# A change to a kernel

A Trainium2 kernel in raw Bass. Each change is traced through the code before it is run; then its result is given, and at the end why.

## The inputs

From the reference program:

~~~python
kernel_name = 'mk_seq_postln_d2_jaxref_r8_989a82'
~~~

The reference program's inputs, by name, type and shape:

~~~text
L0_attn_hidden_states: float32 [4, 512, 256]
L0_attn_Wq: float32 [256, 128]
L0_attn_Wk: float32 [256, 128]
L0_attn_Wv: float32 [256, 256]
L0_attn_Wgk1: float32 [256, 16]
L0_attn_Wgk2: float32 [16, 128]
L0_attn_bgk2: float32 [128]
L0_attn_Wg: float32 [256, 256]
L0_attn_g_norm_weight: float32 [64]
L0_attn_Wo: float32 [256, 256]
L0_ffn_router_w: float32 [256, 8]
L0_ffn_w_gate: float32 [8, 256, 128]
L0_ffn_w_up: float32 [8, 256, 128]
L0_ffn_w_down: float32 [8, 128, 256]
L0_ffn_sw_gate: float32 [256, 256]
L0_ffn_sw_up: float32 [256, 256]
L0_ffn_sw_down: float32 [256, 256]
L1_attn_in_proj_w: float32 [1288, 256]
L1_attn_conv_w: float32 [768, 1, 4]
L1_attn_conv_b: float32 [768]
L1_attn_A_log: float32 [8]
L1_attn_D: float32 [8]
L1_attn_dt_bias: float32 [8]
L1_attn_norm_w: float32 [512]
L1_attn_out_proj_w: float32 [256, 512]
L1_ffn_w_gate: float32 [1024, 256]
L1_ffn_w_up: float32 [1024, 256]
L1_ffn_w_down: float32 [256, 1024]
~~~

## The kernel

This version passes the check below. Parts that the changes do not touch are left out, as marked.

~~~python
import concourse.bass as bass
from concourse import mybir
from contextlib import ExitStack
F32 = mybir.dt.float32
F32R = mybir.dt.float32r
ALU = mybir.AluOpType
ACT = mybir.ActivationFunctionType
AX = mybir.AxisListType
P = 128
D = 256
DC = D // P
BATCH, SEQ = 4, 512
TILES = SEQ // P
EPS = 1e-05
class Phase(ExitStack):
# ... lines 16 to 19 left out
    def semaphore(self, name):
        self.semaphores.append(self.nc.alloc_semaphore(name))
        return self.semaphores[-1]
# ... lines 23 to 25 left out
class Signal:
    def __init__(self, nc, ctx, name, per):
        self.sem, self.per = ctx.semaphore(name), per
    def at(self, b, j):
        assert j > -self.per or (j == -self.per and self.per == 0) or j + self.per >= 1, (j, self.per)
        return (b + 1) * self.per + j
# ... lines 32 to 36 left out
        self.engine, self.steps, self.b, self.n = engine, steps, b, 0
# ... lines 38 to 47 left out
class NextWeights:
    def __init__(self, nc, ctx, name, source, parts, factors=None):
# ... lines 50 to 52 left out
        self.stage = ctx.enter_context(nc.sbuf_tensor(name + "_stage", [P, self.quarter], F32))
        self.arrived, self.hi_done, self.lo_done, self.scaled = (
            Signal(nc, ctx, f"{name}_{n}", k) for n, k in (("arrived", 16), ("hi_done", 1), ("lo_done", 2), ("scaled", 1)))
        self.factors, self.factors_in = factors, ctx.semaphore(name + "_factors_in")
        if factors is not None:
            self.f = ctx.enter_context(nc.sbuf_tensor(name + "_f", [P, BATCH], F32))
# ... lines 59 to 82 left out
class Following:
    def __init__(self, nc, ctx, *wanted):
        self.weights = [NextWeights(nc, ctx, *w) for w in wanted]
# ... lines 86 to 110 left out
def gla_layer(nc, mem, dram, following):
    HEADS, DK, DV = 4, 32, 64
# ... lines 113 to 117 left out
    with Phase(nc) as ctx:
        def sb(name, shape, dt=F32):
            return ctx.enter_context(nc.sbuf_tensor("gla_" + name, shape, dt))
        def sig(name, per):
            return Signal(nc, ctx, "gla_" + name, per)
        x, ident = mem["x"], mem["ident"]
        nxt = Following(nc, ctx, *following)
# ... lines 125 to 132 left out
        xs = [sb("x_hi", [P, DC, SEQ], F32R), sb("x_lo", [P, DC, SEQ], F32R)]
# ... lines 134 to 151 left out
        ps = ctx.enter_context(nc.psum_tensor("gla_ps", [P, 8, 512], F32))
# ... lines 153 to 155 left out
        in_qk, in_w, in_const, in_tokens = (ctx.semaphore("gla_" + n) for n in ("in_qk", "in_w", "in_const", "in_tokens"))
        stats_seen = ctx.semaphore("gla_stats_seen")
        consts, wgk_ps, w_scaled, w_hi, w_lo = (
            ctx.semaphore("gla_" + n) for n in ("consts", "wgk_ps", "w_scaled", "w_hi", "w_lo"))
# ... lines 160 to 164 left out
        x_lo, zc_v, dm_v, qf_v, kf_v, kl_v = (sig(n, 1) for n in ("x_lo", "zc_v", "dm_v", "qf_v", "kf_v", "kl_v"))
# ... lines 166 to 176 left out
        def tile(b, half, u):
            return (b, half, u) if u < TILES else (b + 1, 1 - half, u - TILES)
        block = ctx.enter_context(nc.Block())
        @block.sync
        def _(sp):
# ... lines 182 to 202 left out
            def next_x(n, source):
                sp.wait_ge(x_lo.sem, x_lo.at(n, 0))
# ... lines 205 to 213 left out
        def _(pool):
            prime(pool, ql_p, qb_lo, rstd_p, ogn_p, rs_p)
            nxt.prime_pool(pool)
            pool.memset(ident[:, :], 0.0).then_inc(consts, 1)
            pool.memset(tri[:, :], 1.0).then_inc(consts, 1)
            pool.memset(headmask[:, :], 1.0).then_inc(consts, 1)
            pool.memset(statemask[:, :], 1.0).then_inc(consts, 1)
            pool.memset(ones[:, :], 1.0).then_inc(consts, 1)
            pool.memset(minus_half[:, :], -0.5).then_inc(consts, 1)
            pool.memset(x[:, BATCH * TILES:, :], 0.0)
            pool.wait_ge(consts, 6)
            pool.affine_select(out=ident[:, :], in_=ident[:, :], compare_op=ALU.not_equal, fill=1.0, base=0,
                               pattern=[[-1, P]], channel_multiplier=1).then_inc(consts, 1)
            pool.affine_select(out=tri[:, :], in_=tri[:, :], compare_op=ALU.is_ge, fill=0.0, base=0,
                               pattern=[[1, P]], channel_multiplier=-1).then_inc(consts, 1)
            pool.affine_select(out=headmask[:, :], in_=headmask[:, :], compare_op=ALU.is_ge, fill=0.0, base=0,
                               pattern=[[-DK, HEADS]], channel_multiplier=1).then_inc(consts, 1)
            sm = statemask[:, :].rearrange("p (h e) -> p h e", h=HEADS)
            pool.affine_select(out=sm, in_=sm, compare_op=ALU.is_ge, fill=0.0, base=0,
                               pattern=[[-DK, HEADS], [0, DV]], channel_multiplier=1).then_inc(consts, 1)
            pool.wait_ge(consts, 10)
            pool.affine_select(out=headmask[:, :], in_=headmask[:, :], compare_op=ALU.is_ge, fill=0.0, base=DK - 1,
                               pattern=[[DK, HEADS]], channel_multiplier=-1).then_inc(consts, 1)
            pool.affine_select(out=sm, in_=sm, compare_op=ALU.is_ge, fill=0.0, base=DK - 1,
                               pattern=[[DK, HEADS], [0, DV]], channel_multiplier=-1).then_inc(consts, 1)
            pool.wait_ge(consts, 12)
# ... lines 240 to 273 left out
        def _(act):
            prime(act, x_hi, gate_act, e_ready, qk_act, vg_sb, gs_sb, kt_sb, sq_sb, ot_hi)
            nxt.prime_act(act)
            act.wait_ge(in_x.sem, in_x.at(0, 16))
            act.activation(xs[0][:, :, :], xT[:, :, :], ACT.Copy).then_inc(x_hi.sem, 1)
            act.wait_ge(w_scaled, 1)
            act.wait_ge(in_qk, 16 * QK_PARTS)
            act.activation(w[0][:, 0:W_VG], stage[:, 0:W_VG], ACT.Copy).then_inc(w_hi, 1)
            act.wait_ge(w_scaled, 2)
            act.activation(w[0][:, W_VG:], stage[:, W_VG:], ACT.Copy).then_inc(w_hi, 1)
            def split_x(n):
# ... lines 285 to 296 stand in the diff
                act.wait_ge(dm_v.sem, dm_v.at(n, 1))
                act.wait_ge(kf_v.sem, kf_v.at(n, 0))
                c4 = cum[:, :].rearrange("p (t i) -> p t i", t=TILES)
                act.activation(e_pos[:, :], dm[:, :], ACT.Exp, scale=1.0 / GATE)
                act.activation(e_mid[:, :], c4[:, :, MID], ACT.Exp, scale=1.0 / GATE)
                act.activation(e_all[:, half, :], c4[:, :, P - 1], ACT.Exp, scale=1.0 / GATE)
                act.activation(e_neg[:, :], dm[:, :], ACT.Exp, scale=-1.0 / GATE).then_inc(e_ready.sem, 1)
            def queries_keys(n, half):
                act.wait_ge(qf_v.sem, qf_v.at(n, 1))
                act.activation(q_hi[:, half, :].bitcast(F32R), qf[:, :], ACT.Copy).then_inc(qk_act.sem, 1)
# ... lines 307 to 315 left out
                    last = act.activation(q_dec[:, half, tok], qf[:, tok], ACT.Copy, scale=e_mid[:, t:t + 1])
                last.then_inc(qk_act.sem, 1)
            def values_out(n, half, t):
                act.wait_ge(v_ps.sem, v_ps.at(n, t + 1))
                act.activation(vg[half][:, t, :], VG[t % 2], ACT.Copy).then_inc(vg_sb.sem, 1)
            def gates(n, half, pair):
                act.wait_ge(vg_sb.sem, vg_sb.at(n, 2 * pair + 2))
                g = vg[half][:, 2 * pair:2 * pair + 2, V:2 * V]
                act.activation(g, g, ACT.Silu).then_inc(gs_sb.sem, 1)
            def keys_to_tokens(n, u):
# ... lines 326 to 332 stand in the diff
            decays(0, 0)
            queries_keys(0, 0)
            values_out(0, 0, 2)
            values_out(0, 0, 3)
            split_x(1)
            decayed(0, 0)
            keys_to_tokens(0, 0)
            gates(0, 0, 0)
            gates(0, 0, 1)
            def body(b, half):
                chain = Chain(act, gate_act, b + 1)
                for t in range(TILES):
                    n, _, u = tile(b, half, t + 1)
                    act.wait_ge(o_ps.sem, o_ps.at(b, t + 1))
                    act.wait_ge(ve_v.sem, ve_v.at(b, t))
                    act.activation(sq[:, :], O, ACT.Square).then_inc(sq_sb.sem, 1)
# ... lines 349 to 355 stand in the diff
                        queries_keys(b + 1, 1 - half)
                        values_out(b + 1, 1 - half, 0)
                    elif t == 3:
                        values_out(b + 1, 1 - half, 2)
                    act.wait_ge(t_ps.sem, t_ps.at(b, t + 1))
                    act.activation(oT[0][:, t % 2, :, :], T.rearrange("p (c i) -> p c i", c=V // P),
                                   ACT.Copy).then_inc(ot_hi.sem, 1)
                    if t == 0:
                        gate_log(b + 1, chain)
                    elif t == 1:
                        decays(b + 1, 1 - half)
                    elif t == 2:
# ... lines 368 to 370 left out
                    elif t == 3:
# ... lines 372 to 376 left out
        def _(dve):
            prime(dve, x_lo, zc_v, dm_v, qf_v, kf_v, kl_v, qb_hi, am_v, s_v, og_v, ve_v, ot_lo, res_v, var_v, x_out,
# ... lines 379 to 382 left out
            dve.tensor_tensor(xs[1][:, :, :], xT[:, :, :], xs[0][:, :, :].bitcast(F32), ALU.subtract).then_inc(x_lo.sem, 1)
# ... lines 384 to 392 left out
            dve.wait_ge(consts, 12)
            def split_x(n):
                dve.wait_ge(x_hi.sem, x_hi.at(n, 1))
                dve.tensor_tensor(xs[1][:, :, :], xT[:, :, :], xs[0][:, :, :].bitcast(F32),
                                  ALU.subtract).then_inc(x_lo.sem, 1)
# ... lines 398 to 424 left out
            def spread_hi(n, half, u):
                dve.wait_ge(qk_act.sem, qk_act.at(n, 1))
                dve.wait_ge(a_ps.sem, a_ps.at(n, u - 1))
                dve.tensor_tensor(qb[0][:, u % 2, :, :],
                                  q_hi[:, half, u * P:(u + 1) * P].unsqueeze(1).to_broadcast([P, HEADS, P]),
                                  headmask[:, :].unsqueeze(2).to_broadcast([P, HEADS, P]), ALU.mult).then_inc(qb_hi.sem, 1)
# ... lines 431 to 440 left out
            spread_hi(0, 0, 0)
            spread_hi(0, 0, 1)
            masked(0, 0)
            def body(b, half):
                chain = Chain(dve, tile_step, b)
                for t in range(TILES):
# ... lines 447 to 451 left out
                    dve.tensor_scalar(ve[:, :], ms[:, :], 1.0 / DV, EPS, ALU.mult, ALU.add).then_inc(ve_v.sem, 1)
                    dve.wait_ge(gs_sb.sem, gs_sb.at(b, t // 2 + 1))
                    dve.wait_ge(ogn_p.sem, ogn_p.at(b, t - 1))
                    dve.tensor_tensor(og[:, t % 2, :], O, vg[half][:, t, V:2 * V], ALU.mult).then_inc(og_v.sem, 1)
                    if t < TILES - 1:
                        dve.wait_ge(s_ps.sem, s_ps.at(b, t + 1))
                        if t == 0:
                            dve.tensor_tensor(state[:, :], PST, statemask[:, :], ALU.mult).then_inc(s_v.sem, 1)
                        else:
                            chain.link(dve.tensor_tensor(s_new[:, :], PST, statemask[:, :], ALU.mult))
# ... lines 462 to 467 stand in the diff
                        queries_keys(b + 1)
                    dve.wait_ge(ot_hi.sem, ot_hi.at(b, t + 1))
                    dve.tensor_tensor(oT[1][:, t % 2, :, :], T.rearrange("p (c i) -> p c i", c=V // P),
                                      oT[0][:, t % 2, :, :].bitcast(F32), ALU.subtract).then_inc(ot_lo.sem, 1)
                    if t == 1:
# ... lines 473 to 478 stand in the diff
                    dve.wait_ge(res_v.sem, res_v.at(b, t + 1))
                    chain.link(dve.bn_stats(stats[:, :], res[:, t % 2, :]))
                    dve.sem_inc(stats_seen, 1)
# ... lines 482 to 488 stand in the diff
                split_x(b + 2)
                chain.close()
            each_pair(dve, body)
        @block.tensor
        def _(pe):
            prime(pe, q_ps, k_ps, z_ps, v_ps, a_ps, kt_ps, o_ps, s_ps, t_ps, y_ps)
            pe.wait_ge(in_const, 16 * C_PARTS)
            for c in range(DC):
                last = pe.matmul(ps[:, 0, c * P:(c + 1) * P], wgk1T[:, c * P:(c + 1) * P], wgk2[:, :], start=True, stop=True)
            last.then_inc(wgk_ps, 1)
            pe.wait_ge(w_lo, 1)
            pe.wait_ge(consts, 12)
            def project(n, out, o, done, used):
                pe.wait_ge(x_lo.sem, x_lo.at(n, 1))
# ... lines 503 to 540 left out
            def body(b, half):
                for t in range(TILES):
# ... lines 543 to 567 left out
                    elif t == 1:
# ... lines 569 to 581 left out
                    elif t > 1:
# ... lines 583 to 594 left out
def ffn_layer(nc, mem, dram, name, experts, shared, w, following, out=None):
    PLANES, GROUPS = shared + experts, experts + 1
# ... lines 597 to 600 left out
    with Phase(nc) as ctx:
        def sb(n, shape, dt=F32):
            return ctx.enter_context(nc.sbuf_tensor(f"{name}_{n}", shape, dt))
        def sig(n, per):
            return Signal(nc, ctx, f"{name}_{n}", per)
        x, ident = mem["x"], mem["ident"]
        nxt = Following(nc, ctx, *following)
        x_tok = sb("x_tok", [P, TILES, D])
        xs = [sb("x_hi", [P, 2, DC, SEQ], F32R), sb("x_lo", [P, 2, DC, SEQ], F32R)]
# ... lines 610 to 615 left out
        if experts:
# ... lines 617 to 622 left out
            first, second = sb("first", [P, TILES, experts]), sb("second", [P, TILES, experts])
            combine = sb("combine", [P, 2, TILES, experts])
        ps = ctx.enter_context(nc.psum_tensor(f"{name}_ps", [P, 8, 512], F32))
# ... lines 626 to 629 left out
        consts, ready, absorbed, in_small, stored = (ctx.semaphore(f"{name}_{n}")
                                                     for n in ("consts", "ready", "absorbed", "in_small", "stored"))
        xt_ps, gu_ps, dn_ps = sig("xt_ps", DC), sig("gu_ps", PLANES), sig("dn_ps", GROUPS)
        x_copy, x_hi, hs_act, h_hi = sig("x_copy", 1), sig("x_hi", DC), sig("hs_act", PLANES), sig("h_hi", PLANES)
        x_lo, hf_v, h_lo, acc_v = sig("x_lo", DC), sig("hf_v", PLANES), sig("h_lo", PLANES), sig("acc_v", GROUPS)
# ... lines 635 to 640 left out
        block = ctx.enter_context(nc.Block())
        @block.sync
        def _(sp):
            if experts:
                sp.dma_start(router[:, :, :], dram["router"].rearrange("(c p) e -> p c e", p=P)).then_inc(in_small, 16)
# ... lines 646 to 654 left out
        def _(pool):
            prime(pool, rs_p)
            nxt.prime_pool(pool)
            pool.memset(minus_half[:, :], -0.5).then_inc(consts, 1)
            if experts:
                pool.iota(iota[:, :], [[1, experts]], base=0, channel_multiplier=0,
                          allow_small_or_imprecise_dtypes=True).then_inc(consts, 1)
            pool.wait_ge(consts, 1)
# ... lines 663 to 676 left out
        def _(act):
# ... lines 678 to 688 left out
            def route(b):
# ... lines 690 to 692 left out
                act.activation(ratio[:, :], gap[:, :], ACT.Exp).then_inc(ratio_act.sem, 1)
# ... lines 694 to 723 left out
        def _(dve):
            prime(dve, x_lo, hf_v, h_lo, acc_v, aggr_v, var_v, x_out, ln_step)
            if experts:
                prime(dve, gap_v, route_step, weigh_step, combine_step)
                dve.wait_ge(in_small, 16)
                dve.wait_ge(consts, 2)
                dve.tensor_copy(r2[:, :, 0:experts], router[:, :, :]).then_inc(ready, 1)
                dve.wait_ge(ready, 1)
                dve.tensor_tensor(r2[:, :, experts:], router[:, :, :], r2[:, :, 0:experts].bitcast(F32),
                                  ALU.subtract).then_inc(ready, 1)
            def x_parts(b, half):
                for c in range(DC):
                    dve.wait_ge(x_hi.sem, x_hi.at(b, c + 1))
                    dve.tensor_tensor(xs[1][:, half, c, :], XT[c], xs[0][:, half, c, :].bitcast(F32),
                                      ALU.subtract).then_inc(x_lo.sem, 1)
            def route(b, half, step):
                if step == 0:
# ... lines 741 to 743 left out
                    dve.sem_inc(absorbed, 1)
# ... lines 745 to 752 left out
                elif step == 1:
# ... lines 754 to 760 left out
                else:
                    chain = Chain(dve, combine_step, b)
                    for k, picked in enumerate((first, second)):
# ... lines 764 to 768 left out
                    chain.link(dve.tensor_tensor(combine[:, half, :, :], first[:, :, :], second[:, :, :], ALU.add))
# ... lines 770 to 798 left out
            def body(b, half):
                for j in range(PLANES):
# ... lines 801 to 806 left out
                    if j == PLANES - 1:
# ... lines 808 to 813 left out
                        dve.sem_inc(absorbed, 1)
# ... lines 815 to 832 left out
        def _(pe):
            prime(pe, xt_ps, gu_ps, dn_ps)
            if experts:
                prime(pe, lg_ps)
                pe.wait_ge(ready, 2)
            def bring_x(b):
                pe.wait_ge(x_copy.sem, x_copy.at(b, 1))
                for c in range(DC):
                    pe.wait_ge(x_lo.sem, x_lo.at(b, c - DC + 1))
# ... lines 842 to 867 left out
            def route(b, half):
                pe.wait_ge(x_lo.sem, x_lo.at(b, DC))
# ... lines 870 to 880 left out
            pe.wait_ge(x_lo.sem, x_lo.at(0, DC))
            up(0, 0, 0)
            def body(b, half):
                for j in range(PLANES):
# ... lines 885 to 890 left out
                    if j == ROUTE:
                        if experts:
                            route(b + 1, 1 - half)
                        else:
                            pe.wait_ge(x_lo.sem, x_lo.at(b + 1, DC))
# ... lines 896 to 898 left out
def ssd_layer(nc, mem, dram, w, w_out, following):
    HEADS, HD, N, TAPS = 8, 64, 128, 4
    INNER = HEADS * HD
    XC = INNER // P
    CONV = XC + 2
    PB, PC = XC, XC + 1
    W_Z = CONV * DC * P
    W_DT = W_Z + DC * INNER
    with Phase(nc) as ctx:
        def sb(n, shape, dt=F32):
            return ctx.enter_context(nc.sbuf_tensor("ssd_" + n, shape, dt))
        def sig(n, per):
            return Signal(nc, ctx, "ssd_" + n, per)
        x, ident = mem["x"], mem["ident"]
        nxt = Following(nc, ctx, *following)
        cw, cb = sb("cw", [P, CONV, TAPS]), sb("cb", [P, CONV])
        neg_a, dt_bias, skip = sb("neg_a", [P, HEADS]), sb("dt_bias", [P, HEADS]), sb("skip", [P, HEADS])
        a_log = sb("a_log", [P, HEADS])
        tri = sb("tri", [P, P])
        ones = sb("ones", [P, P])
        after_r = sb("after_r", [P, P], F32R)
        after = after_r[:, :].bitcast(F32)
        minus_half = sb("minus_half", [P, 1])
        x_tok = sb("x_tok", [P, TILES, D])
        xs = [sb("x_hi", [P, 2, DC, SEQ], F32R), sb("x_lo", [P, 2, DC, SEQ], F32R)]
# ... lines 924 to 930 left out
        xc = sb("xc", [P, 2, CONV, SEQ])
        r = [sb("r_hi", [P, HEADS, P], F32R), sb("r_lo", [P, HEADS, P], F32R)]
        m = sb("m", [P, 2, HEADS, P])
        cbm, b_tok = sb("cbm", [P, P]), sb("b_tok", [P, 2, N])
# ... lines 935 to 938 left out
        ssq, ve, rstd = sb("ssq", [P, 2, 1]), sb("ve", [P, 1]), sb("rstd", [P, 2, 1])
        yT = [sb("yT_hi", [P, XC, P], F32R), sb("yT_lo", [P, XC, P], F32R)]
        res, stats, mv = sb("res", [P, 2, D]), sb("stats", [P, 6]), sb("mv", [P, 2, 2])
        var, rs = sb("var", [P, 1]), sb("rs", [P, 2, 1])
        ps = ctx.enter_context(nc.psum_tensor("ssd_ps", [P, 8, 512], F32))
        CV = [ps[:, 0, :], ps[:, 1, :]]
        DT = ps[:, 0, 0:TILES * 2 * HEADS].rearrange("p (t e) -> p t e", t=TILES)
        CUM = ps[:, 0, 0:3 * TILES * HEADS].rearrange("p (k n) -> p k n", k=3)
        SEG = ps[:, 2:4, :].rearrange("p k (h i) -> p (k h) i", h=HEADS // 2)
        YD, YT = ps[:, 4, :], ps[:, 4, :]
# ... lines 949 to 956 stand in the diff
        yo_ps, st_ps = sig("yo_ps", TILES - 1), sig("st_ps", TILES - 1)
        x_copy, x_hi, dt_act, sp_act, decay_act = sig("x_copy", 1), sig("x_hi", DC), sig("dt_act", 1), sig("sp_act", 3), sig("decay_act", 1)
        cv_act, silu_act = sig("cv_act", CONV), sig("silu_act", CONV)
        z_act, xr_act, b_act, e_act, sq_act, yt_hi = (
            sig(n, TILES) for n in ("z_act", "xr_act", "b_act", "e_act", "sq_act", "yt_hi"))
        x_lo, v_v, dt_v, cv_v = sig("x_lo", DC), sig("v_v", 1), sig("dt_v", 1), sig("cv_v", CONV)
        cbm_v, m_v, y_v, yt_lo, res_v, var_v, x_out = (
            sig(n, TILES) for n in ("cbm_v", "m_v", "y_v", "yt_lo", "res_v", "var_v", "x_out"))
        yo_v, s_v = sig("yo_v", TILES - 1), sig("s_v", TILES - 1)
        dt_step, cv_step, y_step, ln_step = (sig("dt_step", 5), sig("cv_step", CONV * (TAPS - 2)),
# ... lines 967 to 970 left out
        SMALL = 5
# ... lines 972 to 975 left out
        def tile(b, half, u):
            return (b, half, u) if u < TILES else (b + 1, 1 - half, u - TILES)
# ... lines 978 to 981 left out
        block = ctx.enter_context(nc.Block())
        @block.sync
        def _(sp):
            sp.dma_start(cw[:, :, :], dram["conv_w"].rearrange("(j p) k -> p j k", p=P)).then_inc(in_small, 16)
            sp.dma_start(cb[:, :], dram["conv_b"].rearrange("(j p) -> p j", p=P), allow_slow_non_contiguous=True).then_inc(in_small, 16)
            for to, n in ((a_log, "A_log"), (dt_bias, "dt_bias"), (skip, "D")):
                sp.dma_start(to[:, :], dram[n].rearrange("(o h) -> o h", o=1).to_broadcast([P, HEADS])).then_inc(in_small, 16)
            nxt.on_sync(sp)
        @block.gpsimd
        def _(pool):
            prime(pool, sm_p, r_hi, r_lo, xdt_p, xd_p, xskip_p, ve_p, rstd_p, rs_p)
            nxt.prime_pool(pool)
            pool.memset(minus_half[:, :], -0.5).then_inc(consts, 1)
            pool.memset(ones[:, :], 1.0).then_inc(consts, 1)
            pool.memset(tri[:, :], 1.0).then_inc(consts, 1)
            pool.memset(cbm[:, :], 1.0).then_inc(consts, 1)
            pool.wait_ge(consts, 4)
            pool.affine_select(out=tri[:, :], in_=tri[:, :], compare_op=ALU.is_ge, fill=0.0, base=0,
                               pattern=[[1, P]], channel_multiplier=-1).then_inc(consts, 1)
            pool.affine_select(out=cbm[:, :], in_=cbm[:, :], compare_op=ALU.is_gt, fill=0.0, base=0,
                               pattern=[[-1, P]], channel_multiplier=1).then_inc(consts, 1)
            pool.wait_ge(consts, 6)
            pool.wait_ge(in_small, 16 * SMALL)
# ... lines 1005 to 1029 left out
            def body(b, half):
                for t in range(TILES):
# ... lines 1032 to 1041 left out
                    pool.sem_inc(absorbed_pool, 1)
# ... lines 1043 to 1045 left out
                    pool.tensor_tensor(rstd[:, t % 2, :], ve[:, :], minus_half[:, :], ALU.pow).then_inc(rstd_p.sem, 1)
                    if t == TILES - 1:
                        decayed_values(*tile(b, half, t + 1))
                    pool.wait_ge(var_v.sem, var_v.at(b, t + 1))
                    pool.wait_ge(x_out.sem, x_out.at(b, t - 1))
                    pool.tensor_tensor(rs[:, t % 2, :], var[:, :], minus_half[:, :], ALU.pow).then_inc(rs_p.sem, 1)
                    spread(*tile(b, half, t + 2))
                    if t in (1, 2):
                        nxt.on_gpsimd(pool, b, t - 1)
            each_pair(pool, body)
        @block.scalar
# ... lines 1057 to 1064 stand in the diff
            def split_x(n, half):
                for c in range(DC):
                    act.wait_ge(xt_ps.sem, xt_ps.at(n, c + 1))
                    act.activation(xs[0][:, half, c, :], CV[c], ACT.Copy).then_inc(x_hi.sem, 1)
            def steps_out(n):
                act.wait_ge(dt_ps.sem, dt_ps.at(n, 1))
                act.wait_ge(v_v.sem, v_v.at(n, 0))
                act.activation(dt2[:, :, :], DT, ACT.Copy).then_inc(dt_act.sem, 1)
            def softplus(n):
                act.wait_ge(v_v.sem, v_v.at(n, 1))
                chain = Chain(act, sp_act, n)
                chain.link(act.activation(absv[:, :, :], v[:, :, :], ACT.Abs))
                chain.link(act.activation(expv[:, :, :], absv[:, :, :], ACT.Exp, scale=-1.0))
                chain.link(act.activation(lnv[:, :, :], expv[:, :, :], ACT.Ln, bias=1.0))
                chain.close()
# ... lines 1080 to 1084 left out
            def conv_silu(n, half, j):
                act.wait_ge(cv_v.sem, cv_v.at(n, j + 1))
                act.activation(xc[:, half, j, :], cv[:, j % 2, :], ACT.Silu).then_inc(silu_act.sem, 1)
            def decays(n, half):
                act.wait_ge(cum_ps.sem, cum_ps.at(n, 1))
                act.activation(decay[:, half, :, :, :].rearrange("p k t h -> p k (t h)"), CUM,
                               ACT.Exp).then_inc(decay_act.sem, 1)
            def tile_x(n, u):
                act.wait_ge(xtr_ps.sem, xtr_ps.at(n, u + 1))
                act.wait_ge(xskip_p.sem, xskip_p.at(n, u - 1))
                act.wait_ge(xdt_p.sem, xdt_p.at(n, u - 1))
                act.activation(xr[:, u % 2, :], XTR, ACT.Copy).then_inc(xr_act.sem, 1)
            def tile_gate(n, u):
                act.wait_ge(z_ps.sem, z_ps.at(n, u + 1))
                act.wait_ge(sq_act.sem, sq_act.at(n, u - 1))
                act.activation(gz[:, u % 2, :], Z, ACT.Silu).then_inc(z_act.sem, 1)
            def tile_b(n, u):
                act.wait_ge(bc_ps.sem, bc_ps.at(n, u + 1))
                act.activation(b_tok[:, u % 2, :], BT, ACT.Copy).then_inc(b_act.sem, 1)
            def tile_decay(n, u):
                act.wait_ge(seg_ps.sem, seg_ps.at(n, u + 1))
                act.wait_ge(yd_ps.sem, yd_ps.at(n, u - 1))
# ... lines 1107 to 1122 stand in the diff
            def body(b, half):
                for t in range(TILES):
                    n, _, u = tile(b, half, t + 1)
                    if t == 0:
                        copy_x(b + 1)
                    else:
                        for j in (2 * t - 2, 2 * t - 1):
                            conv_silu(b + 1, 1 - half, j)
                    tile_x(n, u)
                    if t == 0:
                        split_x(b + 1, 1 - half)
                    if t == 1:
                        steps_out(b + 1)
# ... lines 1136 to 1139 left out
                    tile_gate(n, u)
# ... lines 1141 to 1147 left out
                    else:
                        decays(b + 1, 1 - half)
                    tile_decay(n, u)
                    if t < TILES - 1:
                        conv_last_tap(b + 1, 2 * t + 1)
                    if t == 1:
                        softplus(b + 1)
                        nxt.on_scalar(act, b)
            each_pair(act, body)
        @block.vector
        def _(dve):
# ... lines 1159 to 1169 stand in the diff
                    dve.tensor_tensor(xs[1][:, half, c, :], CV[c], xs[0][:, half, c, :].bitcast(F32),
                                      ALU.subtract).then_inc(x_lo.sem, 1)
            def steps_in(n, chain):
                dve.wait_ge(dt_act.sem, dt_act.at(n, 1))
                chain.link(dve.tensor_tensor(v[:, :, :], dt2[:, :, 0:HEADS], dt2[:, :, HEADS:], ALU.add))
                dve.tensor_tensor(v[:, :, :], v[:, :, :], dt_bias[:, :].unsqueeze(1).to_broadcast([P, TILES, HEADS]),
                                  ALU.add).then_inc(v_v.sem, 1)
            def steps(n, half, chain):
                dve.wait_ge(sp_act.sem, sp_act.at(n, 3))
                chain.link(dve.tensor_scalar_max(v[:, :, :], v[:, :, :], 0.0))
                chain.link(dve.tensor_tensor(dt[:, half, :, :], v[:, :, :], lnv[:, :, :], ALU.add))
                chain.link(dve.tensor_tensor(a[:, half, :, :], dt[:, half, :, :],
                                             neg_a[:, :].unsqueeze(1).to_broadcast([P, TILES, HEADS]), ALU.mult))
# ... lines 1183 to 1186 left out
            def conv_taps(n, j):
                dve.wait_ge(cv_act.sem, cv_act.at(n, j + 1))
                for k in range(1, TAPS):
                    tap = dve.scalar_tensor_tensor(cv[:, j % 2, k:], CV[j % 2][:, 0:SEQ - k],
                                                   cw[:, j, TAPS - 1 - k:TAPS - k], cv[:, j % 2, k:],
                                                   ALU.mult, ALU.add)
                    if k < TAPS - 1:
                        tap.then_inc(cv_step.sem, 1)
                        dve.wait_ge(cv_step.sem, cv_step.at(n, j * (TAPS - 2) + k))
                    else:
                        tap.then_inc(cv_v.sem, 1)
            def masked_bc(n, u):
                dve.wait_ge(b_act.sem, b_act.at(n, u + 1))
                dve.wait_ge(m_v.sem, m_v.at(n, u))
                dve.tensor_tensor(cbm[:, :], CB, tri[:, :], ALU.mult).then_inc(cbm_v.sem, 1)
            def tile_m(n, u):
                dve.wait_ge(cbm_v.sem, cbm_v.at(n, u + 1))
                dve.wait_ge(e_act.sem, e_act.at(n, u + 1))
# ... lines 1205 to 1216 stand in the diff
            def body(b, half):
                chain_y, chain_ln, chain_dt = Chain(dve, y_step, b), Chain(dve, ln_step, b), Chain(dve, dt_step, b + 1)
                for t in range(TILES):
                    n, _, u = tile(b, half, t + 1)
                    yt = y[:, t % 2, :]
                    dve.wait_ge(sq_act.sem, sq_act.at(b, t - 1))
                    dve.wait_ge(yt_ps.sem, yt_ps.at(b, t - 1))
                    if t > 0:
                        dve.wait_ge(yo_ps.sem, yo_ps.at(b, t))
                        dve.tensor_tensor(heads(yt), heads(YO), per_head(decay[:, half, 0, t, :], HD),
# ... lines 1227 to 1256 left out
                    if t < TILES - 1:
                        conv_taps(b + 1, 2 * t)
                    tile_m(n, u)
                    if t < TILES - 1:
                        conv_taps(b + 1, 2 * t + 1)
# ... lines 1262 to 1268 left out
                    dve.sem_inc(absorbed, 1)
                    chain_ln.link(dve.bn_aggr(mv[:, t % 2, :], stats[:, :]))
                    dve.wait_ge(rs_p.sem, rs_p.at(b, t))
                    dve.tensor_scalar_add(var[:, :], mv[:, t % 2, 1:2], EPS).then_inc(var_v.sem, 1)
                    dve.wait_ge(rs_p.sem, rs_p.at(b, t + 1))
                    dve.tensor_scalar(x[:, b * TILES + t, :], res[:, t % 2, :], mv[:, t % 2, 0:1], rs[:, t % 2, :],
                                      ALU.subtract, ALU.mult).then_inc(x_out.sem, 1)
                chain_y.close()
                chain_ln.close()
            each_pair(dve, body)
        @block.tensor
# ... lines 1280 to 1286 stand in the diff
                return (w_out[0][:, c * D:(c + 1) * D], w_out[1][:, c * D:(c + 1) * D])
            def x_by_features(n):
                pe.wait_ge(x_copy.sem, x_copy.at(n, 1))
                pe.wait_ge(decay_act.sem, decay_act.at(n, 0))
                pe.wait_ge(cv_v.sem, cv_v.at(n, 0))
                for c in range(DC):
                    for u in range(TILES):
# ... lines 1294 to 1300 stand in the diff
                        o = W_DT + c * HEADS
                        for part in range(2):
                            pe.matmul(DT[:, u, part * HEADS:(part + 1) * HEADS], xs[0][:, half, c, tok],
                                      w[part][:, o:o + HEADS], start=(u == 0 and c == 0 and part == 0), stop=False,
                                      skip_group_check=True)
                        last = pe.matmul(DT[:, u, 0:HEADS], xs[1][:, half, c, tok], w[0][:, o:o + HEADS], start=False,
                                         stop=(c == DC - 1), skip_group_check=True)
                last.then_inc(dt_ps.sem, 1)
            def conv_in(n, half, j):
                if j < 2:
                    pe.wait_ge(x_lo.sem, x_lo.at(n, DC))
                elif j == 2:
                    pe.wait_ge(dt_act.sem, dt_act.at(n, 1))
                else:
                    pe.wait_ge(cv_v.sem, cv_v.at(n, j - 1))
                for c in range(DC):
                    last = split_matmul(pe, CV[j % 2], wide((j * DC + c) * P, P),
                                        (xs[0][:, half, c, :], xs[1][:, half, c, :]), c == 0, c == DC - 1)
                last.then_inc(cv_ps.sem, 1)
            def sums(n, half):
                pe.wait_ge(dt_v.sem, dt_v.at(n, 1))
                pe.wait_ge(cv_v.sem, cv_v.at(n, CONV - 1))
                for k, mask in enumerate((tri[:, :], after, ones[:, :])):
                    last = pe.matmul(CUM[:, k, :], mask, a[:, half, :, :].rearrange("p t h -> p (t h)"),
                                     start=(k == 0), stop=True, skip_group_check=True)
                last.then_inc(cum_ps.sem, 1)
            def tile_x(n, half, u):
                if u == 0:
                    pe.wait_ge(silu_act.sem, silu_act.at(n, XC))
                pe.wait_ge(s_v.sem, s_v.at(n, u - 1) if u > 0 else s_v.at(n, 0))
                for c in range(XC):
                    last = pe.transpose(XTR[:, c * P:(c + 1) * P], xc[:, half, c, u * P:(u + 1) * P], ident[:, :])
                last.then_inc(xtr_ps.sem, 1)
            def tile_gate(n, half, u):
                pe.wait_ge(res_v.sem, res_v.at(n, u - 1))
                tok = slice(u * P, (u + 1) * P)
                for c in range(DC):
                    last = split_matmul(pe, Z, (xs[0][:, half, c, tok], xs[1][:, half, c, tok]),
                                        wide(W_Z + c * INNER, INNER), c == 0, c == DC - 1)
                last.then_inc(z_ps.sem, 1)
            def tile_bc(n, half, u):
                tok = slice(u * P, (u + 1) * P)
                if u == 0:
                    pe.wait_ge(silu_act.sem, silu_act.at(n, CONV))
                pe.wait_ge(cbm_v.sem, cbm_v.at(n, u))
                pe.transpose(BT, xc[:, half, PB, tok], ident[:, :])
                pe.matmul(CB, xc[:, half, PB, tok], xc[:, half, PC, tok], start=True, stop=True,
                          skip_group_check=True).then_inc(bc_ps.sem, 1)
            def tile_seg(n, u):
                pe.wait_ge(r_hi.sem, r_hi.at(n, u + 1))
                pe.wait_ge(r_lo.sem, r_lo.at(n, u + 1))
                pe.wait_ge(e_act.sem, e_act.at(n, u))
                for g in range(2):
                    hs = slice(g * HEADS // 2, (g + 1) * HEADS // 2)
                    pe.matmul(SEG[:, hs, :], after_r[:, :], r[0][:, hs, :], start=True, stop=False)
# ... lines 1356 to 1370 stand in the diff
                    n, nh, u = tile(b, half, t + 1)
                    if t > 0:
                        pe.wait_ge(s_v.sem, s_v.at(b, t))
                        pe.wait_ge(b_act.sem, b_act.at(b, t + 1))
                        pe.wait_ge(cbm_v.sem, cbm_v.at(b, t + 1))
                        pe.matmul(YO, xc[:, half, PC, tok], state[:, :], start=True, stop=True,
                                  skip_group_check=True).then_inc(yo_ps.sem, 1)
                    pe.wait_ge(m_v.sem, m_v.at(b, t + 1))
                    pe.wait_ge(xdt_p.sem, xdt_p.at(b, t + 1))
                    pe.wait_ge(yt_lo.sem, yt_lo.at(b, t))
                    for h in range(HEADS):
                        cols = slice(h * HD, (h + 1) * HD)
                        last = pe.matmul(YD[:, cols], m[:, t % 2, h, :], xdt[:, t % 2, cols], start=(h == 0),
                                         stop=(h == HEADS - 1), skip_group_check=True)
                    last.then_inc(yd_ps.sem, 1)
                    tile_x(n, nh, u)
# ... lines 1387 to 1392 stand in the diff
                    tile_gate(n, nh, u)
                    if t < TILES - 1:
                        pe.wait_ge(b_act.sem, b_act.at(b, t + 1))
                        pe.wait_ge(xd_p.sem, xd_p.at(b, t + 1))
                        pe.wait_ge(xr_act.sem, xr_act.at(n, u + 1))
                        pe.matmul(PST, b_tok[:, t % 2, :], xd[:, t % 2, :], start=True, stop=True,
                                  skip_group_check=True).then_inc(st_ps.sem, 1)
                    if t > 0:
                        pe.wait_ge(yo_v.sem, yo_v.at(b, t))
                    tile_bc(n, nh, u)
# ... lines 1403 to 1408 left out
                    tile_seg(n, u)
# ... lines 1410 to 1417 left out
def program(nc, dram, out):
    ctx = ExitStack()
    with ctx, ExitStack() as left, ExitStack() as right:
        mem = {"x": ctx.enter_context(nc.sbuf_tensor("x_tokens", [P, (BATCH + 1) * TILES, D], F32)),
               "ident": ctx.enter_context(nc.sbuf_tensor("ident", [P, P], F32))}
        def parts(stack, side, name):
            return [stack.enter_context(nc.sbuf_tensor(f"{name}_{n}", [P, dram[name].shape[1]], F32R, side=side))
# ... lines 1425 to 1479 left out
~~~

## The check

Each version is built for the chip and then run in the instruction-level simulator with its race detector on. The run must end, and the outputs must be finite and agree with the reference within bounds. A version can fail by a data race, a semaphore race, a deadlock, NaN or inf, wrong values, a read of memory that it has not written, or a refusal by the build. The simulator fills memory that was never written with NaN and refuses most reads of bytes that still belong to an earlier tile.

## Change 1, to the kernel above

~~~diff
--- before.py
+++ after.py
@@ -285,12 +285,12 @@
                 act.wait_ge(v_ps.sem, v_ps.at(n, 0))
                 act.wait_ge(in_x.sem, in_x.at(n, 16))
                 act.activation(xs[0][:, :, :], xT[:, :, :], ACT.Copy).then_inc(x_hi.sem, 1)
-            def gate_exp(n, chain):
+            def gate_abs(n, chain):
                 act.wait_ge(z_ps.sem, z_ps.at(n, 1))
                 act.wait_ge(dm_v.sem, dm_v.at(n, 0))
                 chain.link(act.activation(lnz[:, :], Z, ACT.Abs, bias=bgk[:, 0:1]))
+            def gate_log(n, chain):
                 chain.link(act.activation(lnz[:, :], lnz[:, :], ACT.Exp, scale=-1.0))
-            def gate_log(n, chain):
                 chain.link(act.activation(lnz[:, :], lnz[:, :], ACT.Ln, bias=1.0))
                 chain.close()
             def decays(n, half):
@@ -326,7 +326,7 @@
                 act.wait_ge(kt_ps.sem, kt_ps.at(n, u + 1))
                 act.activation(kd_tok[:, u % 2, :], KT, ACT.Copy).then_inc(kt_sb.sem, 1)
             first = Chain(act, gate_act, 0)
-            gate_exp(0, first)
+            gate_abs(0, first)
             gate_log(0, first)
             values_out(0, 0, 0)
             values_out(0, 0, 1)
@@ -349,7 +349,7 @@
                     if u < TILES - 1:
                         keys_to_tokens(n, u)
                     if t == 0:
-                        gate_exp(b + 1, chain)
+                        gate_abs(b + 1, chain)
                     elif t == 1:
                         nxt.on_scalar(act, b)
                     elif t == 2:
@@ -462,6 +462,8 @@
                             dve.scalar_tensor_tensor(state[:, :], state[:, :], e_all[:, half, t:t + 1], s_new[:, :],
                                                      ALU.mult, ALU.add).then_inc(s_v.sem, 1)
                     masked(n, u)
+                    if t != 2:
+                        spread_hi(*tile(b, half, t + 2))
                     if t == 1:
                         gate_min(b + 1)
                     elif t == 2:
@@ -473,6 +475,7 @@
                         gate_sums(b + 1)
                     elif t == 2:
                         keys_lo(b + 1, 1 - half)
+                        spread_hi(*tile(b, half, t + 2))
                     dve.wait_ge(y_ps.sem, y_ps.at(b, t + 1))
                     dve.wait_ge(x_out.sem, x_out.at(b, t - 1))
                     dve.tensor_tensor(res[:, t % 2, :], Y, x[:, b * TILES + t, :], ALU.add).then_inc(res_v.sem, 1)
@@ -482,7 +485,6 @@
                     chain.link(dve.bn_aggr(mv[:, t % 2, :], stats[:, :]))
                     dve.wait_ge(rs_p.sem, rs_p.at(b, t))
                     dve.tensor_scalar_add(var[:, :], mv[:, t % 2, 1:2], EPS).then_inc(var_v.sem, 1)
-                    spread_hi(*tile(b, half, t + 2))
                     dve.wait_ge(rs_p.sem, rs_p.at(b, t + 1))
                     dve.tensor_scalar(x[:, b * TILES + t, :], res[:, t % 2, :], mv[:, t % 2, 0:1], rs[:, t % 2, 0:1],
                                       ALU.subtract, ALU.mult).then_inc(x_out.sem, 1)
@@ -949,8 +951,8 @@
         BT, CB, YO = ps[:, 5, 0:N], ps[:, 5, N:N + P], ps[:, 5, :]
         Z, OUT = ps[:, 6, :], ps[:, 6, 0:D]
         XTR, PST = ps[:, 7, :], ps[:, 7, :]
-        in_small, consts, ready, absorbed, absorbed_pool = (ctx.semaphore("ssd_" + n)
-                                             for n in ("in_small", "consts", "ready", "absorbed", "absorbed_pool"))
+        in_small, consts, masks, ready, absorbed, absorbed_pool = (ctx.semaphore("ssd_" + n)
+                                             for n in ("in_small", "consts", "masks", "ready", "absorbed", "absorbed_pool"))
         xt_ps, dt_ps, cum_ps, cv_ps = sig("xt_ps", DC), sig("dt_ps", 1), sig("cum_ps", 1), sig("cv_ps", CONV)
         z_ps, xtr_ps, bc_ps, seg_ps, yd_ps, yt_ps, out_ps = (
             sig(n, TILES) for n in ("z_ps", "xtr_ps", "bc_ps", "seg_ps", "yd_ps", "yt_ps", "out_ps"))
@@ -1057,8 +1059,6 @@
         def _(act):
             prime(act, x_copy, x_hi, dt_act, sp_act, decay_act, cv_act, silu_act, z_act, xr_act, b_act, e_act, sq_act, yt_hi)
             nxt.prime_act(act)
-            act.wait_ge(in_small, 16 * SMALL)
-            act.activation(neg_a[:, :], a_log[:, :], ACT.Exp).then_inc(ready, 1)
             def copy_x(n):
                 act.wait_ge(xt_ps.sem, xt_ps.at(n, 0))
                 act.activation(x_tok[:, :, :], x[:, bass.ds(n * TILES, TILES), :], ACT.Copy).then_inc(x_copy.sem, 1)
@@ -1107,16 +1107,18 @@
                 act.activation(m[:, u % 2, :, :], SEG, ACT.Exp).then_inc(e_act.sem, 1)
             copy_x(0)
             split_x(0, 0)
+            act.wait_ge(in_small, 16 * SMALL)
+            act.activation(neg_a[:, :], a_log[:, :], ACT.Exp).then_inc(ready, 1)
+            steps_out(0)
+            softplus(0)
             for j in range(CONV):
-                if j == 2:
-                    steps_out(0)
-                    softplus(0)
                 conv_last_tap(0, j)
                 if j % 2:
                     conv_silu(0, 0, j - 1)
                     conv_silu(0, 0, j)
+                if j == 1:
+                    tile_gate(0, 0)
             tile_x(0, 0)
-            tile_gate(0, 0)
             tile_b(0, 0)
             decays(0, 0)
             tile_decay(0, 0)
@@ -1159,11 +1161,7 @@
             prime(dve, x_lo, v_v, dt_v, cv_v, cbm_v, m_v, y_v, yt_lo, res_v, var_v, x_out, yo_v, s_v,
                   dt_step, cv_step, y_step, ln_step)
             dve.wait_ge(consts, 6)
-            dve.wait_ge(in_small, 16 * SMALL)
-            dve.wait_ge(ready, 1)
-            dve.tensor_scalar_mul(neg_a[:, :], neg_a[:, :], -1.0)
-            dve.tensor_copy(after_r[:, :], cbm[:, :]).then_inc(ready, 1)
-            dve.wait_ge(ready, 2)
+            dve.tensor_copy(after_r[:, :], cbm[:, :]).then_inc(masks, 1)
             def split_x(n, half):
                 for c in range(DC):
                     dve.wait_ge(x_hi.sem, x_hi.at(n, c + 1))
@@ -1205,12 +1203,14 @@
                 dve.tensor_tensor(m[:, u % 2, :, :], m[:, u % 2, :, :], cbm[:, :].unsqueeze(1).to_broadcast([P, HEADS, P]),
                                   ALU.mult).then_inc(m_v.sem, 1)
             split_x(0, 0)
-            conv_taps(0, 0)
-            conv_taps(0, 1)
+            dve.wait_ge(in_small, 16 * SMALL)
+            dve.wait_ge(ready, 1)
+            dve.tensor_scalar_mul(neg_a[:, :], neg_a[:, :], -1.0).then_inc(ready, 1)
+            dve.wait_ge(ready, 2)
             first = Chain(dve, dt_step, 0)
             steps_in(0, first)
             steps(0, 0, first)
-            for j in range(2, CONV):
+            for j in range(CONV):
                 conv_taps(0, j)
             masked_bc(0, 0)
             tile_m(0, 0)
@@ -1280,7 +1280,7 @@
         def _(pe):
             prime(pe, xt_ps, dt_ps, cum_ps, cv_ps, z_ps, xtr_ps, bc_ps, seg_ps, yd_ps, yt_ps, out_ps, yo_ps, st_ps)
             pe.wait_ge(consts, 6)
-            pe.wait_ge(ready, 2)
+            pe.wait_ge(masks, 1)
             def wide(o, n):
                 return (w[0][:, o:o + n], w[1][:, o:o + n])
             def wide_out(c):
@@ -1294,7 +1294,7 @@
                         last = pe.transpose(CV[c][:, u * P:(u + 1) * P], x_tok[:, u, c * P:(c + 1) * P], ident[:, :])
                     last.then_inc(xt_ps.sem, 1)
             def step_sizes(n, half):
-                pe.wait_ge(cv_v.sem, cv_v.at(n, 1))
+                pe.wait_ge(x_lo.sem, x_lo.at(n, DC))
                 for u in range(TILES):
                     tok = slice(u * P, (u + 1) * P)
                     for c in range(DC):
@@ -1356,15 +1356,17 @@
                     last = pe.matmul(SEG[:, hs, :], after_r[:, :], r[1][:, hs, :], start=False, stop=True)
                 last.then_inc(seg_ps.sem, 1)
             x_by_features(0)
+            step_sizes(0, 0)
+            pe.wait_ge(dt_act.sem, dt_act.at(0, 1))
             for j in range(CONV):
-                if j == 2:
-                    step_sizes(0, 0)
                 conv_in(0, 0, j)
+                if j == 1:
+                    tile_gate(0, 0, 0)
+                elif j == 3:
+                    tile_seg(0, 0)
+            tile_x(0, 0, 0)
             sums(0, 0)
-            tile_x(0, 0, 0)
-            tile_gate(0, 0, 0)
             tile_bc(0, 0, 0)
-            tile_seg(0, 0)
             def body(b, half):
                 for t in range(TILES):
                     tok = slice(t * P, (t + 1) * P)
@@ -1387,6 +1389,7 @@
                     if t == 0:
                         x_by_features(b + 1)
                     elif t == 1:
+                        pe.wait_ge(cv_v.sem, cv_v.at(b + 1, 1))
                         step_sizes(b + 1, 1 - half)
                     elif t == TILES - 1:
                         sums(b + 1, 1 - half)
~~~

### Trace

1. Hunks in the diff's order.
 - GLA ACT: `gate_exp` becomes `gate_abs`; the Exp link moves into `gate_log` (`lnz`, Z, `gate_act`). Two call sites are renamed.
 - GLA DVE: `spread_hi(*tile(b, half, t + 2))` moves from the end of the trip to just after `masked` (t != 2) or after `keys_lo` (t == 2). It touches `qb[0]`, `q_hi`, `qk_act`, `a_ps`, `qb_hi`.
 - SSD: a new semaphore `masks`.
 - SSD ACT: the `in_small` wait and the `neg_a` Exp move below `split_x(0, 0)`; `steps_out(0)` and `softplus(0)` come before the conv loop; `tile_gate(0, 0)` moves to j == 1.
 - SSD DVE: the `after_r` copy signals `masks`; the `neg_a` negation moves below `split_x`; `steps_in` and `steps` precede all `conv_taps`.
 - SSD PE: the start waits on `masks`; `step_sizes` waits on `x_lo` in place of `cv_v.at(n, 1)`; the prologue is reordered; the body gains `pe.wait_ge(cv_v.sem, cv_v.at(b + 1, 1))`.

2. Gate split. In the prologue the calls are adjacent, so the sequence Abs, Exp, Ln on one chain is unchanged. In the body both calls are in t == 0: Abs before the `t_ps` wait, Exp and Ln after the `oT` copy. The first link is still the Abs that reads Z, so `gate_act` value 1 still means that Z was read. The Chain class is left out, but the number and order of links are the same. Closes.

3. `spread_hi` moved. It waits on `a_ps.at(n, u - 1)` and writes slot `u % 2`, whose last reader is the score of tile u-2.
 - t=0: tile (b,2) needs `a_ps.at(b,1)`, the score of tile 0, which precedes the scores already needed by this point.
 - t=1: tile (b,3) needs `a_ps.at(b,2)`.
 - t=2: tile (b+1,0) needs `a_ps.at(b+1,-1)` = (b+2)*4-1 = `at(b,3)`, and `qk_act.at(b+1,1)`. Could DVE wait here for an ACT step that needs a later DVE step? ACT `queries_keys(b + 1, ...)` needs `qf_v.at(b+1,1)`; DVE's `queries_keys(b + 1)` stands earlier in the same trip, before the `ot_hi` wait. ACT issues its `queries_keys` ahead of its `t_ps` wait. No cycle.
 - t=3: tile (b+1,1) needs `a_ps.at(b+1,0)`, the score of tile (b,3), which does not depend on anything later on DVE.
 `masked` at t=3 needs scores of (b+1,0), whose spread was issued in t=2. Closes.

4. `masks` and `ready`. Pool raises `consts` to 6 after both selects; DVE waits for 6, copies `cbm` to `after_r`, and increments `masks` to 1. PE waits for `masks` 1 before reading `after_r` or `after`. `ready` gets 1 from ACT's Exp, then 2 from DVE's multiply, which waits for `ready` 1 first. DVE waits for 2 before `steps` reads `neg_a`, which meets the skill's warning that a VectorE read after its own write needs a semaphore. One incrementer per value, ordered. Whether Pool waits on `ready` is in left-out lines. Closes for the printed lines.

5. Small inputs. Does anything read `cw`, `cb`, `dt_bias` or `a_log` before `in_small`? ACT waits for 16*SMALL before the Exp and before every `conv_last_tap`. DVE waits for it before `steps_in` and the taps. `copy_x` and `split_x` use none of them. Closes.

6. DT in bank 0. `DT = ps[:, 0, ...]` and `CV[0] = ps[:, 0, :]`. `x_by_features(0)` leaves x transposed in banks 0 and 1; ACT makes `x_hi`, then DVE subtracts from `CV[c]` and raises `x_lo`. `step_sizes(0, 0)` now waits for `x_lo.at(0, DC)`, so both readers of bank 0 have finished. ACT's `steps_out` copies DT and raises `dt_act`; PE waits for `dt_act.at(0, 1)` before `conv_in(0, 0, 0)` overwrites bank 0. These closings hold.

7. Convolution chunks in the prologue, PE trips by hand. CONV = 6, CV has two banks.
 - j=0: waits `x_lo`; writes CV[0], bank 0; raises `cv_ps`.
 - j=1: waits `x_lo`; writes CV[1], bank 1. Then `tile_gate(0, 0, 0)`: its wait is `res_v.at(0, -1)`, one below the base that `prime` supplies, so it passes; it writes bank 6.
 - j=2: `elif j == 2: pe.wait_ge(dt_act.sem, dt_act.at(n, 1))`, then writes CV[0], bank 0, with a starting matmul.
 - j=3: waits `cv_v.at(0, 2)`; j=5: `cv_v.at(0, 4)`.
 Who has read chunk 0 in bank 0 before j=2 overwrites it? ACT `conv_last_tap(0, 0)` (body left out) and DVE `conv_taps(0, 0)`, which reads `CV[j % 2][:, 0:SEQ - k]` for k = 1, 2, 3 and signals `cv_v` only at k = 3.

8. Does `dt_act.at(0, 1)` order the write after those reads? Before the change, `step_sizes` stood between j=1 and j=2 and waited for `cv_v.at(n, 1)`, so `dt_act` came after the taps of chunk 0. Now `step_sizes` waits on `x_lo`, and `dt_act` was raised and waited for before `conv_in(0, 0, 0)` began. At j=2 the wait is already met. No other PE wait between j=0 and j=2 names `cv_v` or `cv_act`. The DVE taps of chunk 0 come after `steps`, which needs three ACT functions and several chained DVE operations, so DVE can be far behind PE. The suspicion is not closed: PE's write of bank 0 is unordered with the reads of chunk 0 by DVE.

9. Could the earlier waits save it by transitivity? `cv_v.at(0, 0)` in `x_by_features` is the primed base, before any tap. `x_lo` comes from `split_x`, ahead of the taps. Neither covers chunk 0. The Trainium skill's PSUM page says that the hardware does not arbitrate two engines on one bank and quadrant, and that a semaphore must guard the bank.

10. Body. At t=1, the added `cv_v.at(b + 1, 1)` precedes `step_sizes`, so `dt_act` again implies that chunk 0 was consumed. Only the prologue lost the edge.

11. Rest of the prologue. `tile_seg(0, 0)` at j=3 needs `r_hi` and `r_lo` from Pool, whose producing lines are left out; the step sizes are finished by DVE before any tap, so no printed cycle arises. ACT's `tile_gate(0, 0)` at j=1 needs `z_ps`, which PE raises without waiting on ACT's later work. `tile_x` ahead of `sums` waits on `silu_act.at(0, 4)`, which ACT reaches from the conv chunks alone. No deadlock found.

12. Weighing. The GLA moves and the `masks` split hold. The unguarded j=2 write of bank 0 in the SSD prologue is on every schedule without an ordering edge, and overlaps the reads of chunk 0. Wrong sums could follow, but a race detector reports the conflicting access first. The forecast is a data race on PSUM bank 0.

Verdict before the run: it fails with a data race (chance of passing: 4 in 100).

### Result

The version failed with a data race.

~~~text
PsumBankConflict: PSUM bank conflict (core 0): Activation READ(ssd_ps) and the earlier PE WRITE(ssd_ps) both use PSUM bank 0, partitions 0-31, and nothing orders them: the earlier instruction is PE instruction #1648 and engine Activation is only synchronized with PE instructions through #1634.
Prior Instruction I-5311 :  PE Matmult out=[dt.float32@ssd_ps_set:[[4096, 128], [1, 512]]] in=[dt.float32r@ssd_x_lo_set:[[2048, 128], [1, 512]], dt.float32r@w_ssd_hi_set+512:[[2576, 128], [1, 128]]] start_tensor_calc=False stop_tensor_calc=False tile_size=(128, 128) tile_position=(0, 0) 
Current Instruction I-4017 : ACT Activation wait:S[ssd_silu_act]>=5 out=[dt.float32@ssd_cv_set:[[1024, 128], [1, 512]]] in=[dt.float32@ssd_ps_set:[[4096, 128], [1, 512]], dt.float32@ssd_cb_set:[[6, 128], [1, 1]], dt.float32@ssd_cw_set+3:[[24, 128], [1, 1]], 0] func=ActivationFunctionType.Identity  update:S[ssd_cv_act]++1
~~~

## Trying a fix

Step 8 found this missing edge. PE #1648 is conv_in(0, 0, 2): weight offset 512 = (2 * DC + 0) * P, bank 0. The unordered ACT read is conv_last_tap(0, 0), tap cw+3. `cv_v.at(n, 1)` covers it and the DVE taps.

~~~diff
--- before.py
+++ after.py
@@ -1312,4 +1312,5 @@
                 elif j == 2:
                     pe.wait_ge(dt_act.sem, dt_act.at(n, 1))
+                    pe.wait_ge(cv_v.sem, cv_v.at(n, 1))
                 else:
                     pe.wait_ge(cv_v.sem, cv_v.at(n, j - 1))
~~~

DVE raises `cv_v` for chunk 0 only after `cv_act` and its last tap, so both readers precede chunk 2. DVE's earlier `steps` needs only `dt_act` and ACT's `softplus`, both independent of chunk 2, so no printed cycle arises. In the body the wait is already met. The remaining risk is `tile_seg(0, 0)` at j == 3: Pool's prologue is left out, and a wait there on `xr_act` before the spread would deadlock. Chance of passing: 86 in 100.

The patched version passed the check.

The pass confirms that the added `cv_v` wait closes the race; the patched version was not run on a chip. It cures the fault: in the prologue PE can no longer start chunk 2 before chunk 0 is consumed, while the new order stays. "needs only `dt_act` and ACT's `softplus`" is false: DVE also waits for `in_small` and `ready`. The Pool risk was a guess at left-out lines. The wait could also stand in the prologue loop before j = 2.

## Why change 1 failed

The deciding rule, from the Trainium skill's PSUM page, is that the hardware does not arbitrate two engines on one bank and quadrant. A chip could be harmed, by a collision or by the taps reading chunk 2's data (not run).

Before the change, `step_sizes(0, 0)` stood between j = 1 and j = 2 and waited for `cv_v.at(n, 1)`, so the `dt_act` wait implied that chunk 0 had been read.

The trace in hindsight. Step 8 decided it. It dwelt on DVE's taps; the message names ACT's last tap, which step 7 listed as a reader.

One side remark in step 11 is false: "which ACT reaches from the conv chunks alone". Before the fourth `silu_act` increment ACT also passes `steps_out(0)`, `softplus(0)` and `tile_gate(0, 0)`; the printed waits still show no cycle.

Steps 2, 4 and 11 rested partly on left-out lines (`Chain`, Pool's waits, the `r_hi` producer). The patched version's pass settles the GLA moves, the `masks` split and the deadlock doubt for the simulator only.

To carry over. When a wait is moved or replaced, check each later write to the same PSUM bank or buffer that relied on it, directly or through another wait, and see that some wait still implies that every engine that reads the earlier contents has read them.
